# A change to a kernel

A Trainium2 kernel in Tile. Each change is traced through the code before it is run; then its result is given, and at the end why.

## The reference

~~~python
import numpy as np
import jax
import jax.numpy as jnp
def _softmax(x, axis=-1):
    return jax.nn.softmax(x, axis=axis)
def _gelu(x):
    return jax.nn.gelu(x, approximate=True)
def _silu(x):
    return jax.nn.silu(x)
def _sigmoid(x):
    return jax.nn.sigmoid(x)
def _layernorm(x, axis=-1, eps=1e-05):
    m = jnp.mean(x, axis=axis, keepdims=True)
    v = jnp.var(x, axis=axis, keepdims=True)
    return (x - m) / jnp.sqrt(v + eps)
def _scatter_add(tgt, idx, src, axis=0):
    return tgt.at[idx].add(src)
def _segment_sum(src, seg, n):
    return jax.ops.segment_sum(src, seg, n)
kernel_name = 'mk_gnn_preln_d1_gnn_r8_e85c33'
def setup_inputs(seed: int=0):
    np.random.seed(seed)
    _w = jnp.asarray
    def _rec_inputs():
        import jax
        import jax.numpy as jnp
        _gk = jax.random.key(seed)
        x = -6.415e-05 + 1 * jax.random.normal(jax.random.fold_in(_gk, 1), (1250, 1024), jnp.float32)
        src = jax.random.randint(jax.random.fold_in(_gk, 2), (20000,), 0, 1250, jnp.int32)
        dst = jax.random.randint(jax.random.fold_in(_gk, 3), (20000,), 0, 1250, jnp.int32)
        _o = jnp.argsort(dst, stable=True)
        src = src[_o]
        dst = dst[_o]
        edge_type_8 = jax.random.randint(jax.random.fold_in(_gk, 12), (20000,), 0, 8, jnp.int32)
        return (x, src, dst, edge_type_8)
    x, src, dst, edge_type_8 = _rec_inputs()
    def _L0_gnn_setup():
        import jax, jax.numpy as jnp
        import numpy as np
        N, D, R, E = (1250, 1024, 8, 10000)
        def _rgcn(x, edge_index, edge_type, weight, root, bias):
            src, dst = (edge_index[0], edge_index[1])
            msgs = x[src]
            out = x @ root + bias
            n = x.shape[0]
            for r in range(weight.shape[0]):
                mask = (edge_type == r).astype(x.dtype)
                sums = jax.ops.segment_sum(msgs * mask[:, None], dst, num_segments=n)
                cnt = jax.ops.segment_sum(mask, dst, num_segments=n)
                mean = sums / jnp.maximum(cnt, 1.0)[:, None]
                out = out + mean @ weight[r]
            return out
        key = jax.random.key(seed)
        ks = jax.random.split(key, 8)
        s = 1.0 / np.sqrt(D)
        x = jax.random.normal(ks[0], (N, D), dtype=jnp.float32)
        edge_index = jax.random.randint(ks[1], (2, E), 0, N, dtype=jnp.int64)
        edge_type = jax.random.randint(ks[2], (E,), 0, R, dtype=jnp.int64)
        weight = jax.random.normal(ks[3], (R, D, D), dtype=jnp.float32) * s
        root = jax.random.normal(ks[4], (D, D), dtype=jnp.float32) * s
        bias = jnp.zeros((D,), dtype=jnp.float32)
        w_gate = jax.random.normal(ks[5], (2 * D, D), dtype=jnp.float32) * (1.0 / np.sqrt(2 * D))
        b_gate = jnp.zeros((D,), dtype=jnp.float32)
        return {'x': x, 'edge_index': edge_index, 'edge_type': edge_type, 'weight': weight, 'root': root, 'bias': bias, 'w_gate': w_gate, 'b_gate': b_gate}
    _L0_gnn_all = _L0_gnn_setup()
    _L0_gnn_in = {k: v for k, v in _L0_gnn_all.items() if k in ('weight', 'root', 'bias', 'w_gate', 'b_gate')}
    del _L0_gnn_all
    return {'x': x, 'src': src, 'dst': dst, 'edge_type_8': edge_type_8, 'L0_gnn_weight': _L0_gnn_in['weight'], 'L0_gnn_root': _L0_gnn_in['root'], 'L0_gnn_bias': _L0_gnn_in['bias'], 'L0_gnn_w_gate': _L0_gnn_in['w_gate'], 'L0_gnn_b_gate': _L0_gnn_in['b_gate']}
def reference(x, src, dst, edge_type_8, L0_gnn_weight, L0_gnn_root, L0_gnn_bias, L0_gnn_w_gate, L0_gnn_b_gate):
    import jax
    import jax.numpy as jnp
    def _L0_gnn_ref(x, edge_index, edge_type, weight, root, bias, w_gate, b_gate):
        import jax, jax.numpy as jnp
        import numpy as np
        N, D, R, E = (1250, 1024, 8, 10000)
        def _rgcn(x, edge_index, edge_type, weight, root, bias):
            src, dst = (edge_index[0], edge_index[1])
            msgs = x[src]
            out = x @ root + bias
            n = x.shape[0]
            for r in range(weight.shape[0]):
                mask = (edge_type == r).astype(x.dtype)
                sums = jax.ops.segment_sum(msgs * mask[:, None], dst, num_segments=n)
                cnt = jax.ops.segment_sum(mask, dst, num_segments=n)
                mean = sums / jnp.maximum(cnt, 1.0)[:, None]
                out = out + mean @ weight[r]
            return out
        u = _rgcn(x, edge_index, edge_type, weight, root, bias)
        z = jnp.concatenate([u, x], axis=1) @ w_gate + b_gate
        h = jnp.tanh(u) * z + x * (1.0 - z)
        return h
    edge_index = jnp.stack([src, dst])
    h = jnp.maximum(_layernorm(x, axis=-1), 0.0)
    x = x + _L0_gnn_ref(h, edge_index, edge_type_8, L0_gnn_weight, L0_gnn_root, L0_gnn_bias, L0_gnn_w_gate, L0_gnn_b_gate)
    return x
_drawn_inputs = setup_inputs
def setup_inputs(seed=0):
    import zlib
    import numpy as np
    out = dict(_drawn_inputs(seed))
    spreads = {'L0_gnn_bias': (0.0, 0.1), 'L0_gnn_b_gate': (0.0, 0.1)}
    factors = {}
    for name, (base, spread) in spreads.items():
        noise = np.random.default_rng([zlib.crc32(name.encode()), seed]).standard_normal(out[name].shape)
        drawn = base * np.exp(spread * noise) if base else spread * noise
        out[name] = jnp.asarray(drawn.astype(out[name].dtype))
    for name, factor in factors.items():
        out[name] = (out[name] * factor).astype(out[name].dtype)
    return out
~~~

## The kernel

This version passes the check below. Parts that the changes do not touch are left out, as marked.

~~~python
from contextlib import ExitStack
from itertools import zip_longest
import concourse.bass as bass
import concourse.tile as tile
from concourse import mybir
from concourse.masks import make_identity
from concourse._compat import with_exitstack
F32 = mybir.dt.float32
BF16 = mybir.dt.bfloat16
I32 = mybir.dt.int32
I16 = mybir.dt.int16
U16 = mybir.dt.uint16
AF = mybir.ActivationFunctionType
OP = mybir.AluOpType
# ... lines 15 to 30 left out
):
# ... lines 32 to 35 left out
    P = 128
    N, D = x.shape
    R = weight.shape[0]
    E = src.shape[0]
    KC = D // P
    KQ = KC // 2
    Q = D // 2
    H = Q // 2
    ND = -(-N // P)
    NP = ND // 2
    NCH = -(-E // P)
    EL = E - (P - 1) * NCH
    G = 2
    R0 = (0, 5, R)
    K = ((28, 14, 13, 12, 11, 10, 9, 8, 7, 6), (20, 10, 8, 7, 7, 6, 5, 5, 4, 3))
    INDEXED = 3
# ... lines 52 to 61 stand in the diff
    NHI = G * ND
    FAR = 1 << 20
    CG = 4
    WIN = 64
    BEFORE = -4000
    GOT = 5
    UB = 4
    LATE = 4
    IDLE = 12
    A11, A12, A22, S1, S2, S3, S4 = range(7)
    A21 = S3
    ORDER = (A11, A12, S2, S3, S1, S4, A22)
    no_wait = mybir.DependencyQuery.ANY_SYNC
    def nrows(d):
        return min(P, N - d * P)
    def block(d):
        return slice(d * P, d * P + nrows(d))
    const = ctx.enter_context(tc.tile_pool(name="const", bufs=1))
    keep = ctx.enter_context(tc.tile_pool(name="keep", bufs=1))
    wpool = ctx.enter_context(tc.tile_pool(name="wpool", bufs=1))
    rows = ctx.enter_context(tc.tile_pool(name="rows", bufs=4))
    dram = ctx.enter_context(tc.tile_pool(name="dram", bufs=1, space=bass.MemoryType.DRAM))
    psum = ctx.enter_context(tc.tile_pool(name="psum", bufs=1, space=bass.MemoryType.PSUM))
    h_dram = dram.tile([N, D], F32, name="h_dram")
    u_dram = [dram.tile([N, D], F32, name=f"u_dram{g}") for g in range(G - 1)]
# ... lines 87 to 93 stand in the diff
    table_more = dram.tile([G * KEYS * MORE, 1], I32, name="table_more")
    edges_dram = dram.tile([3, P, NCH], F32, name="edges_dram")
    lefts_dram = dram.tile([7, P, KQ * Q], F32, name="lefts_dram")
    val_dram = dram.tile([G, KEYS], F32, name="val_dram")
    node_dram = [dram.tile([KEYS, 1], I32, name=f"node_dram{g}") for g in range(G)]
# ... lines 99 to 101 left out
        of = ident.bitcast(BF16)[:, :P]
# ... lines 103 to 109 left out
    class Factors:
        def __init__(self, w, old=None):
            self.w, self.old = w, old
        def load(self, i, j, to, queue=None, k=slice(0, KQ)):
# ... lines 114 to 117 left out
        def load_first(self, k=slice(0, KQ)):
# ... lines 119 to 129 left out
            self.of = {A11: p["b11"], A12: p["b21"], S4: p["b22"], S1: p["t1"], S2: p["t2"],
                       S3: p["t3"], A22: p["t4"]}
# ... lines 132 to 224 left out
        def add(p, a, b, fresh=False, last=True):
# ... lines 226 to 350 left out
        t = [rows.tile([P, D], F32, name="row") for _ in range(4)]
# ... lines 352 to 361 left out
        for _ in range(len(stores) if n is None else n):
# ... lines 363 to 400 left out
    def transposed(aop, part, of, n, relu=False, home=None):
        for half, to in enumerate(((A11, A12), (A21, A22))[part]):
# ... lines 403 to 424 left out
        of = of.bitcast(U16).rearrange("p (h a k r) -> p h a k r", h=2, a=2, r=P)
        for a, to in enumerate(((A11, A12), (A21, A22))[part]):
# ... lines 427 to 431 left out
    def left(aop, parts=range(4)):
# ... lines 433 to 437 left out
    def product(aop, w, to, between=lambda j: None, last=None, pieces=1, second=None, third=None,
                own=(), aside=None, lone=False):
# ... lines 440 to 442 left out
        def add(b, i, fresh=False, at=slice(0, Q), ks=range(KQ)):
# ... lines 444 to 524 left out
    NM = len(mats)
    fac = [Factors(w) for w in mats]
    at_call = [0, 0, 0]
    def step(s, i, between=lambda j: None, second=None):
        if s > 0:
            kind(matrix_of(s), i, between)
            return
        t = [rows.tile([P, D], F32, name="row") for _ in range(2)]
        def beside(j):
            at_call[:] = 0, i, j
            m = matrix_of(1)
            to = {(2, 3): "a", (3, 3): "c", (NP - 1, 2): "b", (NP - 1, 3): "d"}.get((i, j))
            if to:
                m.load(to)
            if (i, j) == (NP - 1, 4):
                inner_sums(m, 0, 0)
            between(j)
        product(h_op[i], fac[s], t, between=beside, second=second, lone=i == NP - 1)
        for part in range(2):
            put(s, i, part, None, t[part])
    steps = iter([(0, i) for i in range(NP)] +
                 [(s, n) for s in range(1, NM - 1) for n in range(7)])
# ... lines 547 to 549 left out
    for _ in range(IDLE - 1):
# ... lines 551 to 553 left out
    node = const.tile([P, G, ND], I32, name="node")
    node_key = const.tile([P, G, ND], I32, name="node_key")
    idx = const.tile([P, G, ND, SLOTS], I32, name="idx")
    rcp = const.tile([P, ND, R], F32, name="rcp")
    w_of = const.tile([P, G, ND, SLOTS], F32, name="w_of")
    most = const.tile([P, 3], F32, name="most")
    ids = const.tile([P, ND], I32, name="ids")
    pos_i = const.tile([P, G, ND], I32, name="pos_i")
    n_pass = const.tile([1, 1], I32, name="n_pass")
    n_over = const.tile([1, 1], I32, name="n_over")
    n_any = const.tile([1, 1], I32, name="n_any")
    n_far = const.tile([1, 1], I32, name="n_far")
    apart = const.tile([P, 1], F32, name="apart")
    h_all = keep.tile([P, NP, 7, KQ, P], F32, name="h_all")
    h_op = [h_all[:, i] for i in range(NP)]
    def rows_of(to, of, at, op=OP.bypass):
# ... lines 570 to 575 stand in the diff
            out=of, out_offset=bass.IndirectOffsetOnAxis(ap=at, axis=0), in_=frm, in_offset=None)
        tc.declare_no_dep(ins.ins, query=no_wait, group=group, reason="rows differ")
        tc.add_to_no_dep_group(group, ins.ins)
    def slot_rows(g, of, to):
        for d in range(ND):
            rows_of(to[:, d, :], of, node_key[:, g, d:d + 1])
    def slot_weights(g, at, w, t, drc):
        n = at.shape[2]
        for r in range(R0[g], R0[g + 1]):
            by, to = rcp[:, :, r], w
            if r > R0[g]:
                by, to = drc, t
                nc.vector.tensor_sub(drc, rcp[:, :, r], rcp[:, :, r - 1])
            nc.vector.scalar_tensor_tensor(to, at, float((r - R0[g]) * N),
                                           by[:, :, None].to_broadcast([P, ND, n]),
                                           op0=OP.is_ge, op1=OP.mult)
            if r > R0[g]:
                nc.vector.tensor_add(w, w, t)
                yield
        nc.vector.scalar_tensor_tensor(w, at, float(FAR), w, op0=OP.is_lt, op1=OP.mult)
    def slot_counts(g, at, t, cum, to):
        n = R0[g + 1] - R0[g]
        nc.vector.memset(cum[:, :, 0:1], float(at.shape[2]))
        for r in range(1, n + 1):
            nc.vector.tensor_single_scalar(t, at, float(r * N), op=OP.is_ge)
            nc.vector.reduce_sum(cum[:, :, r:r + 1], t, axis=AX.X)
            yield
        nc.vector.tensor_sub(to[:, :, R0[g]:R0[g + 1]], cum[:, :, :n], cum[:, :, 1:n + 1])
    table_rows = table.rearrange("(k s) o -> k (s o)", s=SLOTS)
    more_rows = table_more.rearrange("(k s) o -> k (s o)", s=MORE)
    def rows_and_weights(g):
        for d in range(ND):
            ins = nc.gpsimd.indirect_dma_start(
                out=node_dram[g][:, :],
                out_offset=bass.IndirectOffsetOnAxis(ap=pos_i[:, g, d:d + 1], axis=0),
                in_=ids[:, d:d + 1], in_offset=None,
# ... lines 612 to 617 stand in the diff
        nc.gpsimd.dma_start(node[:, g, :], node_dram[g].rearrange("(d p) o -> p (d o)", p=P))
        yield
        yield
        nc.gpsimd.tensor_single_scalar(node_key[:, g, :], node[:, g, :], g * KEYS, op=OP.add)
        for d in range(ND):
            rows_of(idx[:, g, d, :], table_rows, node_key[:, g, d:d + 1])
# ... lines 624 to 626 left out
        of = t[:, o:o + NCH]
        return bass.AP(of.tensor, of.offset, [of.ap[0], (1, m), of.ap[1]])
    def ranks(codes, own, to, same, more, add=False):
        m = same.shape[1]
        own = own[:, None, :].to_broadcast([P, m, NCH])
        for o in range(0, WIN, m):
            nc.vector.tensor_tensor(more if o else same, sliding(codes, o, m), own,
                                    op=OP.is_equal)
            if o:
                nc.vector.tensor_add(same, same, more)
            yield
        while m > 2:
# ... lines 639 to 646 left out
    def out_of_order(codes, a, b):
        nc.vector.tensor_sub(a, codes[:, WIN:], codes[:, WIN - 1:WIN + NCH - 1])
        nc.vector.tensor_sub(b, codes[:, WIN:], codes[:, :NCH])
        nc.vector.scalar_tensor_tensor(a, a, 3.0, b, op0=OP.add, op1=OP.min)
        nc.vector.tensor_reduce(most[:, 2:3], a, axis=AX.X, op=OP.min)
        nc.vector.tensor_single_scalar(most[:, 2:3], most[:, 2:3], 1.5, op=OP.is_lt)
    def places_of(key, rank, to, t):
        nc.vector.scalar_tensor_tensor(t, key, float(SLOTS), rank, op0=OP.mult, op1=OP.add)
        nc.vector.tensor_scalar(to, rank, float(SLOTS), float(FAR), op0=OP.is_ge, op1=OP.mult)
        nc.vector.tensor_add(to, to, t)
    def to_table(row_col, at_i, c):
        ins = nc.gpsimd.indirect_dma_start(
            out=table[:, :],
            out_offset=bass.IndirectOffsetOnAxis(ap=at_i[:, c:c + 1], axis=0),
            in_=row_col[:, c:c + 1], in_offset=None,
# ... lines 662 to 669 stand in the diff
        nc.vector.tensor_single_scalar(val, runs, 2048.0, op=OP.mult)
        val3 = val.rearrange("p (g d) -> p g d", g=G)
        nc.vector.tensor_sub(val3, val3, ids_f[:, None, :].to_broadcast([P, G, ND]))
        nc.gpsimd.dma_start(val_dram.rearrange("g (p d) -> p g d", p=P), val3)
    def larger(of, val, one, junk, to):
        n = of.shape[-1]
        nc.vector.scalar_tensor_tensor(junk[:, :n], of, val, one.to_broadcast([P, n]),
                                       op0=OP.is_gt, op1=OP.mult, accum_out=to)
    room_all = keep.tile([P, 4 * H + 4 * P], F32, name="inner")
    ys_room = [room_all[:, k * Q:(k + 1) * Q] for k in range(2)]
    with ExitStack() as early:
# ... lines 681 to 683 left out
        def load_x(i, part, t=None, pieces=1):
            d = i + part * NP
            n = nrows(d)
            if t is None:
                t = xpool.tile([P, D], F32, name="xt")
            for j in range(pieces):
                at = slice(j * D // pieces, (j + 1) * D // pieces)
                (nc.scalar if j else nc.sync).dma_start(t[:n, at], x[d * P:d * P + n, at])
            return t
        def scratch(i, part):
            return h_op[i][:, 2 * part:2 * part + 2].rearrange("p a k f -> p (a k f)")
        class Normed:
            def __init__(self, d, xt, ht):
                self.d, self.n, self.xt, self.ht = d, nrows(d), xt, ht
# ... lines 698 to 704 left out
            def spread(self):
                n = self.n
                nc.vector.bn_aggr(self.mv[:n], self.st[:n].rearrange("p a b -> p (a b)"))
                nc.scalar.activation(self.sd[:n], self.mv[:n, 1:2], AF.Sqrt, bias=eps[:n])
            def scale(self):
                n = self.n
                nc.vector.reciprocal(self.rs[:n], self.sd[:n])
                nc.vector.scalar_tensor_tensor(self.less[:n], self.mv[:n, 0:1], -1.0, self.rs[:n],
                                               op0=OP.mult, op1=OP.mult)
            def centre(self, parts):
# ... lines 715 to 720 left out
            def relu(self, parts=1):
                n = self.n
                for j in range(parts):
                    at = slice(j * D // parts, (j + 1) * D // parts)
                    nc.scalar.activation(self.ht[:n, at], self.xt[:n, at], AF.Relu,
                                         scale=self.rs[:n], bias=self.less[:n])
# ... lines 727 to 750 left out
        x0.append(load_x(0, 1, pieces=2))
# ... lines 752 to 758 left out
        ix0 = first_part.enter_context(tc.tile_pool(name="ix0", bufs=1))
# ... lines 760 to 762 left out
        for name, of, pad in (("dst", dst, 2 * KEYS), ("typ", etype, R), ("src", src, 0)):
# ... lines 764 to 802 left out
        runs = ix1.tile([P, NHI], F32, name="runs")
        codes = ix1.tile([P, WIN + NCH], I16, name="codes")
        def columns():
            for _ in range(3):
                yield
            late = ix0.tile([P, NCH], F32, name="late")
# ... lines 809 to 822 left out
            row = ix0.tile([P, NCH], F32, name="row")
            nc.vector.scalar_tensor_tensor(row, ed["typ"], float(N), ed["src"],
                                           op0=OP.mult, op1=OP.add)
            for g in range(1, G):
                nc.vector.tensor_scalar(late, ed["typ"], float(R0[g]),
                                        float((R0[g - 1] - R0[g]) * N),
                                        op0=OP.is_ge, op1=OP.mult)
                nc.vector.tensor_add(row_col if g == G - 1 else row, row, late)
# ... lines 831 to 834 left out
            same, more = [ix0.tile([P, WIN // 4, NCH], BF16, name=name) for name in ("same", "more")]
            yield from ranks(codes, codes[:, WIN:], rank, same, more)
            out_of_order(codes, late, row)
# ... lines 838 to 841 left out
            nc.vector.scalar_tensor_tensor(row, most[:, 2:3].to_broadcast([P, NCH]), float(SLOTS),
                                           rank, op0=OP.mult, op1=OP.add)
            places_of(key_col, row, at_i, late)
            yield
        def scatters():
# ... lines 847 to 850 left out
            for k, t in enumerate((key_col, row_col.bitcast(F32), rank)):
                nc.sync.dma_start(edges_dram[k], t)
            yield
        def order():
            with tc.tile_pool(name="sort", bufs=1) as sp:
# ... lines 856 to 861 left out
                for _ in range(3):
                    yield
                of_nodes(in_table, sp.tile([P, NHI, SLOTS], F32, name="is_edge"), runs, val, ids_f)
                v_bc = sp.tile([P, G, KEYS], F32, name="v_bc")
                nc.gpsimd.dma_start(v_bc.rearrange("p g k -> p (g k)"),
                                  val_dram.rearrange("(o g) k -> o (g k)", o=1)
                                  .to_broadcast([P, G * KEYS]))
                for _ in range(4):
                    yield
                junk = sp.tile([P, KEYS], BF16, name="junk")
                for g in range(G):
# ... lines 873 to 879 stand in the diff
                for _ in range(3):
                    yield
        HEAVY = True
        def turn(i, blocks, second, *of):
            def flat(t):
                return t.rearrange("p a k f -> p (a k f)")
            to, of = (room_all[:, :D], flat(second)), [flat(t) for t in of]
            for part in range(2):
                b = blocks[part]
# ... lines 889 to 891 left out
            for part in range(2):
                whole_again(h_op[i], part, to[part], blocks[part].n)
                yield
        def norms():
            for _ in range(3):
# ... lines 897 to 905 left out
            left(h_op[1])
# ... lines 907 to 911 left out
            b2 = [Normed(2 + part * NP, x2[part], scratch(NP - 1, part)) for part in range(2)]
# ... lines 913 to 917 left out
            turn_of = turn(2, b2, h_op[3][:, 0:2], h_op[3][:, S2:S3 + 1], h_op[4][:, S2:S3 + 1])
            next(turn_of)
# ... lines 920 to 922 left out
            next(turn_of)
# ... lines 924 to 983 left out
        def norms_and_index():
            later = index()
            for heavy in norms():
                if not heavy:
                    next(later)
# ... lines 989 to 992 left out
        while going[0]:
            s, i = next(steps)
            def on(j):
                if going[0]:
                    going[0] = next(todo, 0) is None
            step(s, i, on, second_block if (s, i) == (0, 0) else None)
    with ExitStack() as edges_part:
        gpool = edges_part.enter_context(tc.tile_pool(name="gpool", bufs=GOT))
        upool = edges_part.enter_context(tc.tile_pool(name="upool", bufs=UB))
        small = edges_part.enter_context(tc.tile_pool(name="small", bufs=1))
        drc = small.tile([P, ND], F32, name="drc")
        fresh = [GOT]
        def got():
            t = gpool.tile([P, D], F32, name="got")
            if fresh[0]:
                nc.vector.memset(t, 0.0)
                fresh[0] -= 1
            return t
        def weights(g):
            t_w = got()[:, :ND * SLOTS].rearrange("p (d k) -> p d k", k=SLOTS)
            yield from slot_weights(g, idx[:, g], w_of[:, g], t_w, drc)
        def counts(g):
            t = got()
            yield from slot_counts(
                g, idx[:, g], t[:, :ND * SLOTS].rearrange("p (d k) -> p d k", k=SLOTS),
# ... lines 1018 to 1021 left out
        def add_slot(u, g, d, k, at, w):
            n = nrows(d)
            t = got()
            nc.gpsimd.indirect_dma_start(
                out=t[:n], out_offset=None, in_=y[g][:, :],
                in_offset=bass.IndirectOffsetOnAxis(ap=at[:n, d, k:k + 1], axis=0),
                bounds_check=y[g].shape[0] - 1, oob_is_err=False)
# ... lines 1029 to 1065 stand in the diff
            def to(d, u):
                n = nrows(d)
# ... lines 1068 to 1087 stand in the diff
            for g in range(G):
                for d in range(ND):
                    if K[g][d] < SLOTS:
                        nc.vector.reduce_max(far_k[:, g * ND + d:g * ND + d + 1],
                                             w_of[:, g, d, K[g][d]:], axis=AX.X)
            nc.vector.reduce_max(most[:, 1:2], far_k, axis=AX.X)
            for _ in range(30):
                yield
            while at_call[1:] != [6, 2]:
# ... lines 1097 to 1099 left out
            nc.vector.tensor_single_scalar(beyond, beyond, 0.0, op=OP.is_gt)
# ... lines 1101 to 1103 left out
        def largest(*pairs):
            p = sum_bank("ps_q")
            for k, (of, to) in enumerate(pairs):
                nc.tensor.transpose(p[:1, k * P:(k + 1) * P], of, ident)
            for k, (of, to) in enumerate(pairs):
                nc.vector.reduce_max(to, p[:1, k * P:(k + 1) * P], axis=AX.X)
        def whole(of, to, add, least):
            nc.vector.tensor_scalar(of, of, float(add), float(least), op0=OP.add, op1=OP.max)
            nc.vector.tensor_copy(to, of)
        def passes_over(*more):
            top = const.tile([1, 1], F32, name="top")
            largest((most[:, 0:1], top), *more)
            whole(top, n_over, MORE - SLOTS, 0.0)
            nc.vector.tensor_single_scalar(n_over, n_over, 2, op=OP.arith_shift_right)
        def any_over():
            bad = const.tile([1, 1], F32, name="bad")
# ... lines 1120 to 1130 stand in the diff
            step(s, i)
            s, i = next(steps)
        def beside_group():
            yield
            while at_call[2] != 2:
# ... lines 1136 to 1138 left out
            for g in range(G):
# ... lines 1140 to 1142 left out
        def weights_of_groups():
            as_reciprocals()
            yield
            for g in range(G):
# ... lines 1147 to 1149 left out
        class Passes:
            def __init__(self):
                scratch, edges_of = got(), got()
# ... lines 1153 to 1158 left out
                for k, t in enumerate((self.key_col, row_col, self.done)):
                    nc.gpsimd.dma_start(t, edges_dram[k])
                self.row_col = row_col.bitcast(I32)
                nc.vector.tensor_single_scalar(self.done, self.done, float(-SLOTS), op=OP.add)
                self.far_more = part_of(G * ND * MORE).bitcast(I32)
# ... lines 1164 to 1167 left out
                self.w, self.t = [part_of(ND * MORE).rearrange("p (d k) -> p d k", k=MORE)
                                  for _ in range(2)]
                self.cum, self.more = [part_of(ND * n).rearrange("p (d r) -> p d r", r=n)
                                       for n in (R + 1, R)]
            def to_table(self):
                under, where, done = self.under, self.where, self.done
                nc.gpsimd.dma_start(table_more.rearrange("(p f) o -> p (f o)", p=P), self.far_more)
                nc.vector.tensor_single_scalar(under, done, 0.0, op=OP.is_lt)
# ... lines 1176 to 1188 left out
            def next(self):
                nc.vector.tensor_single_scalar(self.done, self.done, float(-MORE), op=OP.add)
        def far_ranks():
            t = got()
            key, row, rank, at, tmp = [t[:, k * NCH:(k + 1) * NCH] for k in range(5)]
            win = t[:, 5 * NCH:].bitcast(I16)[:, :WIN + NCH]
            same, more = [got()[:, :4 * NCH].bitcast(BF16).rearrange("p (m c) -> p m c", c=NCH)
# ... lines 1196 to 1199 left out
            first = codes_dram[:P * NCH].rearrange("(p c) -> p c", c=NCH)
# ... lines 1201 to 1221 left out
        def order_again():
# ... lines 1223 to 1234 left out
            for g in range(G):
# ... lines 1236 to 1244 left out
                for _ in rows_and_weights(g):
                    pass
        def counts_over():
            def load(of):
                return nc.values_load(
                    of[0:1, 0:1], min_val=0, max_val=E // MORE,
                    skip_runtime_bounds_check_because="no more passes than edges")
            with tc.If(load(n_any) > 0):
                with tc.If(load(n_far) > 0):
                    far_ranks()
                    order_again()
                    for g in range(G):
                        for _ in counts(g):
# ... lines 1258 to 1260 left out
                with tc.If(over > 0):
                    p = Passes()
                    with tc.For_i(0, over, 1):
                        p.to_table()
                        for g in range(G):
                            slot_rows(g, more_rows, p.at)
                            for _ in slot_counts(g, p.at, p.t, p.cum, p.more):
                                pass
                        nc.vector.tensor_add(rcp, rcp, p.more)
                        p.next()
        ready = beside_group()
        def on(j):
            next(ready, None)
        while (s, i) != BEGIN:
            step(s, i, on)
            s, i = next(steps)
            if (s, i) == (BEGIN[0], BEGIN[1] - 1):
                for _ in ready:
                    pass
                counts_over()
                ready = weights_of_groups()
        def with_ready(e):
# ... lines 1283 to 1291 stand in the diff
                                skip_runtime_bounds_check_because="no more passes than edges")
        with tc.If(passes > 0):
            def further(g, d, ks, at, w):
                n = nrows(d)
                u = upool.tile([P, D], F32, name="u")
                rows_of(u[:n], u_dram[-1][:, :], node[:n, g, d:d + 1])
                for k in ks:
                    add_slot(u, g, d, k, at, w)
                nc.gpsimd.indirect_dma_start(
                    out=u_dram[-1][:, :],
                    out_offset=bass.IndirectOffsetOnAxis(ap=node[:n, g, d:d + 1], axis=0),
                    in_=u[:n], in_offset=None)
            for g in range(G):
                for d in range(ND):
                    if K[g][d] < SLOTS:
                        further(g, d, range(K[g][d], SLOTS), idx[:, g], w_of[:, g])
            p = Passes()
            with tc.For_i(0, passes, 1):
                p.to_table()
                for g in range(G):
                    slot_rows(g, more_rows, p.at)
                    for _ in slot_weights(g, p.at, p.w, p.t, drc):
                        pass
                    for d in range(ND):
# ... lines 1316 to 1325 stand in the diff
            rows_of(t[:n], hr_dram[:, :], node[:n, LG, d:d + 1])
            us[d] = u
            return lambda: nc.vector.tensor_add(u[:n], u[:n], t[:n])
        def place_of(what, i, part):
            o = ("z", "d").index(what)
# ... lines 1331 to 1340 stand in the diff
                n = nrows(d)
                to_rows(out, t[:n], node[:n, LG, d:d + 1], "out")
        PIECES = ((2, Q), (4, H), (4, 0))
        piece_at = small.tile([P, len(PIECES)], I32, name="piece_at")
        for k, (m, o) in enumerate(PIECES):
            nc.vector.tensor_scalar(piece_at[:, k:k + 1], node[:, LG, ND - 1:], float(m),
                                    float(o * m // D), op0=OP.mult, op1=OP.add)
        def scatter_piece(o, t):
            m = dict((o, m) for m, o in PIECES)[o]
            k = PIECES.index((m, o))
            n = nrows(ND - 1)
            to_rows(out.rearrange("n (m c) -> (n m) c", m=m), t[:n, o:o + D // m],
                    piece_at[:n, k:k + 1], "out")
        def gate_bias(i):
# ... lines 1355 to 1388 stand in the diff
                    transposed(u_op[i % 2], part, us.pop(d), n,
# ... lines 1390 to 1431 stand in the diff
                if s == LAST and (i, k) in hooks:
                    hooks[i, k]()
            step(s, i, beside_h)
            s, i = next(steps, (NM, 0))
        rest()
        store_rows()
        for i in range(NP):
            t = [rows.tile([P, D], F32, name="row") for _ in range(2)]
            def finish(part, of, c0, more=None):
                d = 2 * i + part
                n = nrows(d)
                at = slice(c0, c0 + of.shape[-1])
# ... lines 1444 to 1461 stand in the diff
                    finish(1, t[1][:, Q:], Q)
                if j == 5:
                    finish(0, t[0][:, :Q], 0)
                    outs.append((2 * i, t[0]))
                if i + 1 < NP:
                    gate_u(i + 1, j)
            def beside_last(j):
# ... lines 1469 to 1471 left out
                elif j == 3:
                    finish(0, t[0][:, :Q], 0)
                    finish(0, t[0][:, Q:], Q)
                elif j == 4:
                    finish(1, t[1][:, Q:], Q)
                    scatter_piece(Q, t[1])
                elif j == 5:
                    outs.append((2 * i, t[0]))
                    scatter_outs()
            def finish_last(of, c0, more=None):
                finish(1, of, c0, more)
                if more is not None:
                    scatter_piece(c0, t[1])
            if i < NP - 1:
                product(u_op[i % 2], fac[NM - 1], t, between=beside_u,
                        own=("ps_n", "ps_q"),
                        last=lambda *of: finish(1, *of))
                outs.append((2 * i + 1, t[1]))
            else:
                product(u_op[i % 2], fac[NM - 1], t, between=beside_last, last=finish_last,
                        own=("ps_n", "ps_q"),
                        pieces=2, second=lambda: None,
                        aside=lambda: got()[:, :Q],
                        third=lambda c: finish(0, c, Q, got()[:, :Q]))
_INS = ["x", "src", "dst", "edge_type_8", "L0_gnn_weight", "L0_gnn_root", "L0_gnn_bias",
        "L0_gnn_w_gate", "L0_gnn_b_gate"]
def kernel(**inputs):
# ... lines 1499 to 1503 left out
    for name in _INS:
        a = _np.ascontiguousarray(inputs[name])
        arrays[f"in_{name}_dram"] = a
        args.append(nc.dram_tensor(f"in_{name}_dram", a.shape, mybir.dt.from_np(a.dtype),
                                   kind="ExternalInput").ap())
    args.append(nc.dram_tensor("out_0_dram", inputs["x"].shape, F32, kind="ExternalOutput").ap())
# ... lines 1510 to 1513 left out
~~~

## The check

Each version is built for the chip and then run in the instruction-level simulator with its race detector on. The run must end, and the outputs must be finite and agree with the reference within bounds. A version can fail by a data race, a semaphore race, a deadlock, NaN or inf, wrong values, a read of memory that it has not written, or a refusal by the build. The simulator fills memory that was never written with NaN and refuses most reads of bytes that still belong to an earlier tile. Tile gives a tile its slot at its first write; tiles of one tag take their slots in the order in which the code first writes them, while other ready work may be reordered; a deadlock over slots is found when the kernel is built.

## Change 1, to the kernel above

~~~diff
--- before.py
+++ after.py
@@ -52,10 +52,12 @@
     LAST = R + 1
     CALLS = 5
     BEGIN = (5, 2)
+    CHANGE = (8, 2)
     REGULAR = ((1, 5), (1, 3, 5))
     LOADED = (3,)
     SHARE = (9, 11, 9, 11, 9, 11, 10)
-    ENDS = 5
+    GATE = 6
+    U_LATER = range(4, 9)
     SLOTS = max(max(k) for k in K)
     MORE = 4
     KEYS = ND * P
@@ -87,7 +89,6 @@
     hr_dram = dram.tile([N, D], F32, name="hr_dram")
     z_dram = dram.tile([N, D], F32, name="z_dram")
     xh_dram = dram.tile([N, D], F32, name="xh_dram")
-    last_dram = dram.tile([N, D], F32, name="last_dram")
     codes_dram = dram.tile([WIN + NCH * P], I16, name="codes_dram")
     y = [dram.tile([(R0[g + 1] - R0[g]) * N, D], F32, name=f"y{g}") for g in range(G)]
     table = dram.tile([G * KEYS * SLOTS, 1], I32, name="table")
@@ -570,6 +571,9 @@
         nc.gpsimd.indirect_dma_start(
             out=to, out_offset=None, in_=of,
             in_offset=bass.IndirectOffsetOnAxis(ap=at, axis=0), compute_op=op)
+    def rests():
+        for _ in range(3):
+            nc.gpsimd.memset(apart, 0.0)
     def to_rows(of, frm, at, group):
         nc.gpsimd.memset(apart, 0.0)
         ins = nc.gpsimd.indirect_dma_start(
@@ -612,6 +616,7 @@
                 bounds_check=KEYS - 1, oob_is_err=False)
             tc.declare_no_dep(ins.ins, query=no_wait, group="nodes", reason="places differ")
             tc.add_to_no_dep_group("nodes", ins.ins)
+            rests()
             if d % 2:
                 yield
         yield
@@ -662,8 +667,7 @@
             bounds_check=G * KEYS * SLOTS - 1, oob_is_err=False)
         tc.declare_no_dep(ins.ins, query=no_wait, group="scatter", reason="each edge has its own slot")
         tc.add_to_no_dep_group("scatter", ins.ins)
-        for _ in range(3):
-            nc.gpsimd.memset(apart, 0.0)
+        rests()
     def of_nodes(in_table, is_edge, runs, val, ids_f):
         nc.vector.tensor_single_scalar(is_edge, in_table, float(FAR), op=OP.is_lt)
         nc.vector.reduce_sum(runs, is_edge, axis=AX.X)
@@ -873,7 +877,8 @@
                     for d in range(ND):
                         c = g * ND + d
                         larger(v_bc[:, g, :], val[:, c:c + 1], one, junk, pos[:, c:c + 1])
-                        yield
+                        if d % 3:
+                            yield
                     nc.vector.tensor_copy(pos_i[:, g, :], pos[:, g * ND:(g + 1) * ND])
                     for _ in rows_and_weights(g):
                         pass
@@ -1029,37 +1034,38 @@
             w = w[:n, d, k:k + 1]
             nc.vector.scalar_tensor_tensor(u[:n], t[:n], w, u[:n], op0=OP.mult, op1=OP.add)
         us = {}
-        def new_u(d):
+        def new_u(d, g=0):
+            if g == G - 1 and d in U_LATER:
+                return h_op[d - U_LATER[0]][:, :2].rearrange("p a k f -> p (a k f)")
             return upool.tile([P, D], F32, name="u")
         def first_u(g, d):
             n = nrows(d)
-            u = new_u(d)
+            u = new_u(d, g)
             if g == 0:
                 nc.sync.dma_start(u[:n], bias[None, :].to_broadcast([n, D]))
             else:
                 rows_of(u[:n], u_dram[g - 1][:, :], node[:n, g, d:d + 1])
             return u
-        def edges(g, blocks, to, late=0, more={}):
-            nb = len(blocks)
-            starts = [late + sum(K[g][d] for d in blocks[:b]) for b in range(nb + 1)]
-            leaves = [starts[b + 1] - 1 + GOT for b in range(nb)]
-            reads = [max(-1, starts[b] - (9 if d in more else 5),
-                         leaves[b - UB] if b >= UB else -1) for b, d in enumerate(blocks)]
+        def edges(g, to, late=0, more={}, lag=GOT):
+            blocks = range(ND)
+            starts = [late + sum(K[g][:d]) for d in range(ND + 1)]
+            leaves = [starts[d + 1] - 1 + lag for d in blocks]
+            reads = [max(-1, starts[d] - (9 if d in more else 5),
+                         leaves[d - UB] if lag and d >= UB else -1) for d in blocks]
             u, then = {}, {}
             for t in range(-1, leaves[-1] + 4):
-                for b, d in enumerate(blocks):
-                    if starts[b] <= t < starts[b + 1]:
-                        k = t - starts[b]
-                        add_slot(u[d], g, d, k, idx[:, g], w_of[:, g])
-                for b, d in enumerate(blocks):
-                    if t == leaves[b]:
+                for d in blocks:
+                    if starts[d] <= t < starts[d + 1]:
+                        add_slot(u[d], g, d, t - starts[d], idx[:, g], w_of[:, g])
+                for d in blocks:
+                    if t == leaves[d]:
                         then[t + 3] = to(d, u[d])
                 if then.get(t):
                     then[t]()
-                for b, d in enumerate(blocks):
-                    if t == reads[b]:
+                for d in blocks:
+                    if t == reads[d]:
                         u[d] = first_u(g, d)
-                    if d in more and t == starts[b] - 4:
+                    if d in more and t == starts[d] - 4:
                         more[d](d, u[d])
                 yield
         def u_back(g):
@@ -1068,20 +1074,22 @@
                 to_rows(u_dram[g][:, :], u[:n], node[:n, g, d:d + 1], f"u{g}")
             return to
         def spread(e, total, of):
-            share = [0 if s == LAST and n > ENDS else SHARE[n] for s, n in of]
-            parts, said = CALLS * sum(share), [0, 0]
+            def share(s, n):
+                return SHARE[n] if s <= LAST else GATE
+            parts = sum(share(*a) * (CALLS if a[0] <= LAST else 7) for a in of)
+            said = [0, 0]
             def between(k):
-                s, n, _ = at_call
-                said[0] += 0 if s == LAST and n > ENDS else SHARE[n]
+                said[0] += share(*at_call[:2])
                 while said[1] < min(total, -(-total * said[0] // parts)):
                     next(e, None)
                     said[1] += 1
-                if said[0] == parts:
+                if said[0] >= parts:
                     for _ in e:
                         pass
             return between
-        def kinds(s, n, last):
-            return [(a, b) for a in range(s, last + 1) for b in range(7) if (a, b) >= (s, n)]
+        def kinds(first, end):
+            return [(a, b) for a in range(first[0], NM) for b in range(7 if a <= LAST else NP)
+                    if first <= (a, b) < end]
         def passes_needed():
             far_k = got()[:, :NHI]
             nc.vector.memset(far_k, 0.0)
@@ -1120,11 +1128,11 @@
             passes_over((most[:, 2:3], bad))
             whole(bad, n_far, 0.0, 0.0)
             nc.vector.tensor_max(n_any, n_over, n_far)
-        def beside(e, total, s, i, last):
-            between = spread(e, total, kinds(s, i, last))
-            while s <= last:
+        def beside(e, total, s, i, end):
+            between = spread(e, total, kinds((s, i), end))
+            while (s, i) != end:
                 step(s, i, between)
-                s, i = next(steps, (NM, 0))
+                s, i = next(steps)
             return s, i
         s, i = next(steps)
         while s <= INDEXED:
@@ -1283,9 +1291,9 @@
             for _ in e:
                 next(ready, None)
                 yield
-        first_group = with_ready(edges(0, range(ND), u_back(0), LATE))
+        first_group = with_ready(edges(0, u_back(0), LATE))
         next(first_group)
-        s, i = beside(first_group, sum(K[0]) + LATE + 1, s, i, R0[2] - 1)
+        s, i = beside(first_group, sum(K[0]) + LATE + 1, s, i, CHANGE)
         rest()
         store_rows()
         passes = nc.values_load(n_pass[0:1, 0:1], min_val=0, max_val=E // MORE,
@@ -1316,10 +1324,6 @@
                         further(g, d, range(MORE), p.at, p.w)
                 p.next()
         LG = G - 1
-        HELD = 4
-        def to_last(d, u):
-            n = nrows(d)
-            nc.sync.dma_start(last_dram[d * P:d * P + n, :], u[:n])
         def add_hr(d, u):
             n = nrows(d)
             t = got()
@@ -1331,10 +1335,10 @@
             if i % 2:
                 w = fac[NM - 1].spare[o].rearrange("p k n -> p (k n)")
                 return w[:, part * D:(part + 1) * D]
-            return h_op[2 * o + part][:, :2].rearrange("p a k f -> p (a k f)")
+            return h_op[2 * o + part][:, S1:S2 + 1].rearrange("p a k f -> p (a k f)")
         def pair(i):
             return [(part, 2 * i + part, nrows(2 * i + part)) for part in range(2)]
-        hs, xhs, adds, outs = {}, {}, [], []
+        xhs, outs = {}, []
         def scatter_outs():
             while outs:
                 d, t = outs.pop(0)
@@ -1355,34 +1359,46 @@
             for part, d, n in pair(i):
                 nc.sync.dma_start(place_of("z", i, part)[:n],
                                   b_gate[None, :].to_broadcast([n, D]))
+        def gate_xh(i):
+            for part, d, n in pair(i):
+                if i:
+                    rows_of(place_of("z", i, part)[:n], xh_dram[:, :], node[:n, LG, d:d + 1],
+                            OP.add)
+                else:
+                    xhs[part] = rows.tile([P, D], F32, name="row")
+                    rows_of(xhs[part][:n], xh_dram[:, :], node[:n, LG, d:d + 1])
+        def gate_z(i):
+            for part, d, n in pair(i):
+                rows_of(place_of("z", i, part)[:n], z_dram[:, :], node[:n, LG, d:d + 1], OP.add)
+        def gate_zd(i):
+            for part, d, n in pair(i):
+                zt, dt = place_of("z", i, part), place_of("d", i, part)
+                nc.vector.scalar_tensor_tensor(zt[:n], zt[:n], -1.0, dt[:n], op0=OP.mult,
+                                               op1=OP.mult)
+                if not i:
+                    nc.vector.tensor_add(zt[:n], zt[:n], xhs[part][:n])
         def gate_rows(i, j):
-            if j == 2 and i + 1 < NP:
-                gate_bias(i + 1)
-            if j == 0:
-                for part, d, n in pair(i):
-                    xhs[part] = got()
-                    rows_of(xhs[part][:n], xh_dram[:, :], node[:n, LG, d:d + 1])
-            if j == (0 if i else 3):
-                for part, d, n in pair(i):
-                    rows_of(place_of("z", i, part)[:n], z_dram[:, :], node[:n, LG, d:d + 1],
-                            OP.add)
-            elif j == (2 if i else 5):
-                for part, d, n in pair(i):
-                    zt, dt = place_of("z", i, part), place_of("d", i, part)
-                    nc.vector.tensor_mul(zt[:n], zt[:n], dt[:n])
-                    nc.vector.tensor_add(zt[:n], zt[:n], xhs[part][:n])
+            if i == 0 and j == 3:
+                gate_z(0)
+            elif i == 0 and j == 5:
+                gate_zd(0)
+            elif i and j == 0:
+                gate_xh(i)
+            if i + 1 < NP:
+                if j == 2:
+                    gate_bias(i + 1)
+                elif j == 5:
+                    gate_z(i + 1)
         class Lefts:
             def __init__(self, of):
                 self.of = of
             def __getitem__(self, at):
                 return self.of[at[1]][(at[0], *at[2:])]
-        u_op = [Lefts([h_op[NP - 1][:, k] for k in (A11, A12)] + [a[:, S2] for a in h_op]),
-                Lefts([a[:, S3] for a in h_op] + [a[:, S1] for a in h_op[:2]])]
+        u_op = [Lefts([a[:, S3] for a in h_op] + [h_op[NP - 1][:, k] for k in (S1, S2)]),
+                Lefts([a[:, S4] for a in h_op] + [a[:, A22] for a in h_op[:2]])]
         def gate_h(i):
             for part, d, n in pair(i):
-                hs[part] = got()
-                rows_of(hs[part][:n], h_dram[:, :], node[:n, LG, d:d + 1])
-                nc.scalar.activation(place_of("d", i, part)[:n], us[d][:n], AF.Tanh)
+                nc.scalar.activation(place_of("d", i, part)[:n], us[d][:n], AF.Tanh, scale=-1.0)
         def gate_turned(i, parts=range(2)):
             for part, d, n in pair(i):
                 if part in parts:
@@ -1390,42 +1406,29 @@
                                home=None if i else lambda half: sum_bank(("ps_n", "ps_q")[half]))
             if 1 in parts:
                 left(u_op[i % 2])
-        def gate_less(i):
+        def gate_d(i):
             for part, d, n in pair(i):
-                dt = place_of("d", i, part)
-                nc.vector.tensor_sub(dt[:n], dt[:n], hs[part][:n])
+                rows_of(place_of("d", i, part)[:n], h_dram[:, :], node[:n, LG, d:d + 1], OP.add)
         def gate_u(i, j):
             if j == 2:
                 gate_h(i)
             elif j == 3:
                 gate_turned(i)
-            elif j == 4:
-                gate_less(i)
-        def gate_load(i, j):
-            if j == 0:
-                for part, d, n in pair(i):
-                    u = new_u(d)
-                    nc.sync.dma_start(u[:n], last_dram[d * P:d * P + n, :])
-                    adds.append(add_hr(d, u))
-            elif j == 2:
-                while adds:
-                    adds.pop(0)()
-        def with_hr(d):
-            return 0 < d < HELD
+                gate_d(i)
+            elif j == 6:
+                gate_zd(i)
         def first_hr(d, u):
             n = nrows(d)
             rows_of(u[:n], hr_dram[:, :], node[:n, LG, d:d + 1], OP.add)
         def keep_u(d, u):
             us[d] = u
-        blocks = [*range(HELD, ND), *range(HELD)]
-        last = edges(LG, blocks, lambda d, u: (keep_u if with_hr(d) else add_hr if d < HELD
-                                               else to_last)(d, u), LATE,
-                     {d: first_hr for d in blocks if with_hr(d)})
+        last = edges(LG, lambda d, u: (add_hr if d < 3 else keep_u)(d, u), LATE,
+                     {d: first_hr for d in range(3, ND)}, 0)
         next(last)
-        between = spread(last, LATE + sum(K[LG]) + GOT + 4, kinds(s, i, LAST))
+        between = spread(last, LATE + sum(K[LG]) + 4, kinds((s, i), (NM - 1, NP - 2)))
         hooks = {(5, 0): lambda: gate_bias(0), (5, 1): lambda: gate_h(0),
                  (5, 2): lambda: gate_turned(0, (0,)), (5, 3): lambda: gate_turned(0, (1,)),
-                 (6, 4): lambda: gate_less(0)}
+                 (5, 4): lambda: gate_d(0), (6, 0): lambda: gate_xh(0)}
         while s < NM - 1:
             def beside_h(k):
                 between(k)
@@ -1444,18 +1447,18 @@
                 to = t[part][:n, at]
                 if more is None:
                     nc.vector.tensor_mul(to, of[:n], place_of("d", i, part)[:n, at])
-                    nc.vector.tensor_add(to, to, place_of("z", i, part)[:n, at])
+                    nc.vector.tensor_sub(to, place_of("z", i, part)[:n, at], to)
                 else:
                     nc.vector.tensor_mul(more[:n], of[:n], place_of("d", i, part)[:n, at])
-                    nc.vector.tensor_add(to, to, more[:n])
+                    nc.vector.tensor_sub(to, to, more[:n])
             def beside_u(j):
+                at_call[:] = NM - 1, i, j
                 if i == 0 and j == 0:
                     fac[NM - 1].make_t4()
+                between(j)
                 gate_rows(i, j)
                 if j == 1:
                     scatter_outs()
-                if i + 2 < NP:
-                    gate_load(i + 2, j)
                 if j == (3 if i else 5):
                     finish(0, t[0][:, Q:], Q)
                 if j == (4 if i else 5):
~~~

### Trace

1. Hunks in order.
 - Constants: `CHANGE = (8, 2)`, `GATE = 6` and `U_LATER = range(4, 9)` are added; `ENDS` goes.
 - `last_dram` goes.
 - `rests()` holds three Pool memsets of `apart`. It is called after each node scatter and in `to_table`.
 - `order()` yields only if `d % 3`.
 - `new_u(d, g)`: for the last group, d=4..8 live in `h_op[0..4][:, :2]`; the rest stay in `upool`.
 - `edges` runs blocks 0..9 in order, with a `lag`.
 - `spread` and `kinds` count gate steps too, and `beside` ends at a pair.
 - The first group ends at (8,2) and the last group starts there.
 - `place_of` moves to slots S1:S2+1. `u_op` moves to S3, S4, A22 and two slots of `h_op[4]`.
 - Gate: tanh with `scale=-1.0`, h added by DMA, xh added into z, signs turned, `finish` subtracts.
 - `last` uses `add_hr` for d<3, `first_hr` for d>=3, lag 0, and runs on into (10,2).

2. Sizes. N=1250 gives ND=10, NP=5; D=1024, KQ=4. `h_op[k][:, :2]` holds 2*4*128 = 1024 floats per partition, exactly one row block. No pool grows. `rests()` on Pool touches only `apart`, in SBUF, which is legal.

3. Gate algebra. d = tanh(-u) + h = h - tanh(u). With Z the bias and z sum, zt = -Z*d = Z*(tanh(u)-h). Adding xh gives the old value. `finish` computes zt - P*d = zt + P*(tanh(u)-h). For i=0 xh is added after the product, through `xhs`. For i>0 `gate_zd(i)` runs at j==6 of i-1, and xh is accumulated afterwards at j==0 of i. z arrives at j==5, before j==6. The signs and orders agree.

4. Gate storage. ORDER reads A11, A12, S2, S3, S1, S4, A22. Does `gate_bias(0)` at (5,0) overwrite a live left? It writes slots 3 and 4 of `h_op[0..3]`, last read by kinds 2 and 4, so it does not. `u_op[0]` takes S3 of all five plus `h_op[4]` S1 and S2, first written at (5,2), and is disjoint from `place_of`. `u_op[1]` takes S4 and A22 of `h_op[0..1]`, written during gate product 0, after kind 6. This closes by slot numbers.

5. Last group timeline. K[1] = 20,10,8,7,7,6,5,5,4,3 with LATE=4 gives starts 4,24,34,42,49,56,62,67,72,76,79. With lag 0, leaves are 23,33,41,48,55,61,66,71,75,78. The loop runs t=-1..81, which is 83 yields. The opening `next(last)` does t=-1, so after c further calls t=c-1.

6. Spread. `kinds((8,2),(10,3))`: s=8, n=2..6 has shares 9+11+9+11+10 = 50; s=9 has 70; three gate entries have 6 each, times 7. So parts = 5*120 + 126 = 726 and total = 83. `LAST = R + 1` and `while s < NM - 1` with hooks at `s == LAST` fit NM=11.

7. Are A11 and A12 still needed when u 4 is written? reads[4] = 49-9 = 40, so c=41 needs said > 40*726/83 = 349.9. After (9,1), said = 250+45+55 = 350, so this is the fifth call of (9,1). The write goes to `h_op[0]`. If the five calls follow the five pairs, pair 0 has already been multiplied. d=5 at t=47 needs said > 411, inside (9,3), past both kinds. The body of `kind` is left out; the count points to deliberate placing.

8. `upool` has UB=4 and now holds d=0,1,2,3,9. reads[9] = 76-9 = 67, so c=68 needs said > 586, which is (9,6) fourth call at 590. us[0] was popped by the (5,2) hook. No slot cycle.

9. Are u's complete before `gate_h`? For i=1 it runs at (10,0) j=2: said 618, c=71, t=70, against leaves 41 and 48. For i=2: said 660, t=75, against 55 and 61. For i=3: said 702, t=80, against 66 and 71. Block 9 leaves at 78. All are ready.

10. Who writes `hr_dram` before its first read? `add_hr` gathers `hr_dram[:, :]` at once when t == leaves[0] = 23; only the vector add waits until t+3. c=24 needs said > 23*726/83 = 201.2. After (8,5) said = 45+55+45+55 = 200, c=23, t=22. The first call of (8,6) gives said 210; 83*210/726 = 24.008, so c=25 and t=23 is run. The gather is therefore traced in call 0 of (8,6).

11. Which matrix is hr? The list `mats` is left out, but the passing code pins it. Old group 1 starts after s=7 and gathers `y[1]` from t=4, early in (8,0), so all eight relations are s=0..7. Root and the h half of the gate are s=8 and s=9. Old `first_hr` for d=1 ran at t=50 of 88 over 650 parts: said > 369.3, with s=8 worth 350, so in (9,0). A passing read there means hr is s=8, not s=9.

12. Is matrix 8 finished at call 0 of (8,6)? The factors are `A22: p["t4"]`, last in ORDER. The seven products form a Winograd scheme, in which A22 times t4 completes the lower left quarter. That kind has only begun, so those outputs for the later pairs do not exist. Block d=0 is gathered through `node[:n, LG, d]`, the busiest nodes, which are spread over all 1250 rows. A gather traced before the stores cannot wait on them; the dependency tracking makes the later store wait on the gather instead.

13. Could lag have covered this? The old code put block 0 at start 34 with leave 34+20-1+5 = 58, well into s=9. The change puts it first and removes the lag. For d=1, t=33 needs said > 288.6, the last call of (9,0), later than the old first read. d=2 and above are later still. Only block 0 is early. Its sum feeds u 0, then tanh and the gate product.

14. Other places. `rest()` and `store_rows()` now run mid-matrix at (8,2); their bodies are left out. Fewer yields in `order()` only shift work. The accumulating DMAs onto z and d follow writes to the same tiles, which the generated waits order; the Trainium skill's DMA page requires such a wait around an accumulate.

15. Weighing. The early read of `hr_dram` in step 10 follows from counts and does not depend on schedule. Unwritten rows or halves of the DRAM tile are NaN in the simulator, so block 0's gather meets NaN. The upper rows may already be stored after kind 5, but NaN is the likely first sign. The residual doubt is the left-out store schedule.

Verdict before the run: it produces NaN or inf (chance of passing: 27 in 100).

### Result

The version produced NaN or inf.

~~~text
NonfiniteError: hr_dram_76 has 42496 nan elements, 32.421875% of the runs that the gather moves
~~~

## Trying a fix

Steps 10 and 12 found it: the message's `hr_dram` is that tile, and its 42496 NaN elements are 83 pieces of 512 columns in block 0's 128 by 1024 gather. The repair must delay only block 0's departure; restoring the lag would shift every block.

~~~diff
--- before.py
+++ after.py
@@ -1050,5 +1050,5 @@
             blocks = range(ND)
             starts = [late + sum(K[g][:d]) for d in range(ND + 1)]
-            leaves = [starts[d + 1] - 1 + lag for d in blocks]
+            leaves = [starts[d + 1] - 1 + (lag or (0 if d else 14)) for d in blocks]
             reads = [max(-1, starts[d] - (9 if d in more else 5),
                          leaves[d - UB] if lag and d >= UB else -1) for d in blocks]
~~~

Block 0 now leaves at t=37, in the third call of (9,1), while the passing kernel already read `hr_dram` in the third call of (9,0). Blocks 1 and 2 leave at 33 and 41, so the callbacks at 36, 40 and 44 stay distinct. The loop still yields 83 times, and u 0 is ready before (9,5). Five `got` slots suffice. The main risk is a second fault in the gate's reused storage or `rows` slots, which the first one hid. Chance of passing: 72 in 100.

The patched version passed the check.

The pass confirms that block 0's early departure was the fault, since nothing else moved; the patched version was not run on a chip. It cures the fault and gives up the early hr sum for u 0 alone. The `14` counts steps of `edges`, which `spread` deals out to the calls, and orders nothing by itself, so a new `SHARE`, `K` or `CHANGE` needs a recount. The lines that trace the last stores of s=8 are left out, so that they precede t=37 rests on the pass. "must delay only block 0's departure" is too strong: a gather in a hook of s=9, no earlier than the fifth call of (9,0), where block 1 already reads `hr_dram` in the patched version, should do too (not run). "83 pieces of 512 columns" is arithmetic; the message gives no shape and names no block.

## Why change 1 failed

The rule, outside the body of a `For_i`: a gather gets only those stores into its DRAM tile that are traced before it. Tile orders a store traced later behind the gather, so no wait can bring its data in. It comes from the trace order of the code, and the message bears it out. Before the change, the place of block 0 late in `blocks` kept this gather behind the matrix that fills the tile. Even without `GOT` in `leaves` it would have come at t=53, after the passing read for d=1 at t=50. A chip would gather whatever the DRAM held, so its result is harmed too (not run).

The trace in hindsight. The verdict was right. Steps 10 and 12 decided it, and the counts of step 10 hold. Step 4 is false in "It writes slots 3 and 4 of `h_op[0..3]`": `gate_bias(0)` writes only "z", so `h_op[0..1]`; "d" takes `h_op[2..3]`. Step 4 also gives `u_op[1]` S4 of `h_op[0..1]` only, where the code takes S4 of all five. Its conclusion stands. Step 11 is false in "early in (8,0)": t=4 falls in the fourth of its five calls, and what the step infers stands. Steps 7, 10, 11 and 12 rested on left-out lines: the body of `kind` with its five calls, the order of `mats` and which quarter the last product finishes. The patched version left blocks 1 and 2 where they were and passed, which bears out step 13: only block 0 was early. The runs do not settle that just the lower left quarter was missing.

To carry over. When a change moves a gather from a DRAM tile, or the stores that fill the tile, recount where each is traced, and check that every store whose bytes the gather may read is traced before it.
